# A change to a kernel

A Trainium2 kernel in raw Bass. Each change is traced through the code before it is run; then its result is given, and at the end why.

## The inputs

From the reference program:

~~~python
kernel_name = 'mk_audio_tower_d4_tok_audfeat512_r4_869778'
~~~

The reference program's inputs, by name, type and shape:

~~~text
x: float32 [4, 750, 128]
L0_tok_W: float32 [128, 640]
L0_tok_b: float32 [128]
L0_tok_gamma: float32 [128]
L0_tok_beta: float32 [128]
L0_attn_W_qkv: float32 [128, 256]
L0_attn_gn_qkv_scale: float32 [256]
L0_attn_gn_qkv_bias: float32 [256]
L0_attn_rel_emb: float32 [32, 511]
L0_attn_gn_out_scale: float32 [128]
L0_attn_gn_out_bias: float32 [128]
L0_ffn_rc_w1: float32 [128, 128, 3]
L0_ffn_rc_b1: float32 [128]
L0_ffn_rc_w2: float32 [10, 128, 3]
L0_ffn_rc_b2: float32 [10]
L0_ffn_sh_w1: float32 [512, 128, 9]
L0_ffn_sh_b1: float32 [512]
L0_ffn_sh_w2: float32 [128, 512, 1]
L0_ffn_sh_b2: float32 [128]
L0_ffn_e_w1: float32 [10, 128, 512]
L0_ffn_e_b1: float32 [10, 512]
L0_ffn_e_w2: float32 [10, 512, 128]
L0_ffn_e_b2: float32 [10, 128]
L0_ffn_ln_g: float32 [128]
L0_ffn_ln_b: float32 [128]
L1_attn_Wq: float32 [128, 128]
L1_attn_bq: float32 [128]
L1_attn_Wk: float32 [128, 128]
L1_attn_bk: float32 [128]
L1_ffn_attn_w: float32 [128, 1]
L1_ffn_attn_b: float32 [1]
L1_ffn_gate_w: float32 [128, 8]
L1_ffn_gate_b: float32 [8]
L1_ffn_w1: float32 [8, 128, 512]
L1_ffn_b1: float32 [8, 512]
L1_ffn_w2: float32 [8, 512, 128]
L1_ffn_b2: float32 [8, 128]
L2_attn_W1: float32 [128, 10]
L2_attn_W2: float32 [10, 128]
L2_ffn_router_w: float32 [128, 8]
L2_ffn_router_b: float32 [8]
L2_ffn_Wi: float32 [8, 128, 512]
L2_ffn_Wh: float32 [8, 128, 512]
L2_ffn_b: float32 [8, 512]
L2_ffn_Wo: float32 [8, 128, 128]
L2_ffn_bo: float32 [8, 128]
L3_attn_Wl: float32 [16, 128, 128]
L3_attn_bl: float32 [16, 128]
L3_attn_Wq: float32 [16, 128, 32]
L3_attn_Wk: float32 [16, 128, 32]
L3_attn_Wv: float32 [16, 128, 32]
L3_attn_Wo: float32 [128, 512]
L3_attn_bo: float32 [128]
L3_ffn_Wg: float32 [128, 8]
L3_ffn_W1: float32 [8, 128, 512]
L3_ffn_b1: float32 [8, 512]
L3_ffn_W2: float32 [8, 512, 128]
L3_ffn_b2: float32 [8, 128]
L3_ffn_ln_g: float32 [128]
L3_ffn_ln_b: float32 [128]
L3_ffn_out_g: float32 [128]
L3_ffn_out_b: float32 [128]
~~~

## The kernel

This version passes the check below. Parts that the changes do not touch are left out, as marked.

~~~python
from contextlib import ExitStack
import numpy as np
import concourse.bass as bass
from concourse import mybir
ALU = mybir.AluOpType
ACT = mybir.ActivationFunctionType
AX = mybir.AxisListType
F32 = mybir.dt.float32
BF16 = mybir.dt.bfloat16
U32 = mybir.dt.uint32
F32R = mybir.dt.float32r
P = 128
B = 4
# ... lines 14 to 22 left out
LP = TILES * P
LEAD = 8
ZW = LEAD + B * LP
BANK = 512
class Chain:
    def __init__(self, eng, sem, turn=0, per_turn=0):
        self.eng, self.sem, self.base, self.per_turn, self.n = eng, sem, turn * per_turn, per_turn, 0
    def link(self, ins):
        self.n += 1
        ins.then_inc(self.sem, 1)
        self.eng.wait_ge(self.sem, self.base + self.n)
# ... lines 34 to 37 left out
class Alloc:
# ... lines 39 to 51 left out
    def sb(self, name, shape, dt=F32):
        return self.ctx.enter_context(self.nc.sbuf_tensor(f"{self.stage}_{name}", shape, dt))
    def ps(self, name, shape, dt=F32):
        return self.ctx.enter_context(self.nc.psum_tensor(f"{self.stage}_{name}", shape, dt))
    def sem(self, name):
        self.used.append(self.ctx.enter_context(self.nc.semaphore(f"{self.stage}_{name}")))
        return self.used[-1]
    def sems(self, name, n):
        return [self.sem(f"{name}{i}") for i in range(n)]
# ... lines 61 to 64 left out
def load_constants(nc, io, K):
    with ExitStack() as ctx:
# ... lines 67 to 69 left out
        filled = a.sem("filled")
# ... lines 71 to 82 left out
        def _(dve):
            nc.vector.memset(K["avg_sel"][:], 0.0).then_inc(cleared, 1)
            nc.vector.memset(K["spread_sel"][:], 0.0).then_inc(cleared, 1)
            nc.vector.memset(K["zT"][:], 0.0).then_inc(filled, 1)
# ... lines 87 to 94 stand in the diff
        w = a.sb("w", [P, CONTEXT, P])
        cols = a.sb("cols", [P, 3])
        stats = a.sb("stats", [P, 2 * B * 6])
        mv = a.sb("mv", [P, 2])
# ... lines 99 to 104 stand in the diff
        @block.sync
        def _(sp):
# ... lines 107 to 112 stand in the diff
            pe.wait_ge(x_in, 16)
            with pe.Fori(0, B) as b:
                for half in range(2):
                    pe.wait_ge(acc_used, b * 2 + half + 1)
# ... lines 117 to 122 left out
        def _(act):
# ... lines 124 to 127 left out
                    act.wait_ge(conv_done, b * 2 + half + 1)
                    nc.scalar.activation(h_chunk(hT, b, half), acc[half][:, 0:HALF], ACT.Relu,
                                         bias=cols[:, 0:1]).then_inc(acc_used, 1)
            act.wait_ge(var_done, 1)
# ... lines 132 to 137 stand in the diff
                    nc.vector.bn_stats(stats[:, bass.ds(b * 12 + half * 6, 6)],
                                       h_chunk(hT, b, half)).then_inc(y_done, 1)
            dve.wait_ge(y_done, 2 * B)
            nc.vector.bn_aggr(mv[:], stats[:]).then_inc(var_done, 1)
            dve.wait_ge(var_done, 1)
            dve.wait_ge(sd_done, 1)
            c = Chain(dve, chain)
# ... lines 145 to 147 left out
            c.link(nc.vector.tensor_tensor(s[:, 3:4], cols[:, 2:3], s[:, 3:4], ALU.subtract))
            c.link(nc.vector.tensor_scalar(hT[:], hT[:], s[:, 2:3], s[:, 3:4], ALU.mult, ALU.add))
def layer_norm(nc, K, name, src="hT", affine_d=None, add=False, out=None, ahead=()):
# ... lines 151 to 154 left out
    def x_chunk(c):
        b, half = CHUNKS[c]
        return z_chunk(zT, b, half) if src == "zT" else h_chunk(hT if src == "hT" else src, b, half)
    with ExitStack() as ctx:
# ... lines 159 to 227 left out
        def _(act):
# ... lines 229 to 231 left out
            def copies(c):
                nc.scalar.copy(dev[c][:], d[c % D][:, 0:HALF]).then_inc(act_copied, 1)
# ... lines 234 to 285 left out
STAGES = {}
AHEAD = {}
def audio_tower(nc, io, out, scratch):
    with ExitStack() as ctx:
        a = Alloc(nc, ctx, "tower")
        K = {
            "ident": a.sb("ident", [P, P]),
            "mean_all": a.sb("mean_all", [P, P]),
            "center": a.sb("center", [P, P]),
            "avg_sel": a.sb("avg_sel", [P, 2, 32]),
            "spread_sel": a.sb("spread_sel", [P, 2, P]),
# ... lines 297 to 304 left out
        K["gathered"] = a.sems("gathered", B)
        K["scattered3"] = a.sems("scattered3_", 2)
        K["first_back"] = a.sem("first_back")
        K["second_back"] = a.sems("second_back", B)
        ahead_in = a.sems("ahead_in", len(STAGES))
        load_constants(nc, io, K)
        for n in range(len(STAGES)):
            with ExitStack() as ctx_n:
                early = Alloc(nc, ctx_n, f"early{n}")
                K["ahead"] = [early.sb(f"w{i}", shape) for i, (shape, _) in enumerate(AHEAD.get(n, ()))]
                K["ahead_in"] = ahead_in[n]
                if n > 0:
# ... lines 317 to 323 stand in the diff
PAIRS = B * HEADS0
REL_L = 256
REL = 2 * REL_L - 2
FAR = L - 1 - REL
SKEW_TILES = REL // P + 1
SKEW_W = [REL - P * t for t in range(SKEW_TILES)]
SKEW_PAD = [-(-w // P) * P for w in SKEW_W]
SKEW_ROW = BANK + P
QUARTER = (L + 3) // 4
QUARTERS = (0, QUARTER, HALF, HALF + QUARTER - 1)
LEFT_PART = (0, 0, 1, 1, 0, 2)
RIGHT_PART = (0, 1, 0, 1, 2, 0)
NPART = len(LEFT_PART)
def split3(nc, c, parts, src, rest, done):
    c.link(nc.vector.tensor_copy(parts[0], src))
    c.link(nc.vector.tensor_tensor(rest, src, parts[0], ALU.subtract))
    c.link(nc.vector.tensor_copy(parts[1], rest))
    c.link(nc.vector.tensor_tensor(rest, rest, parts[1], ALU.subtract))
    nc.vector.tensor_copy(parts[2], rest).then_inc(done, 1)
HIGH_BITS = 0xFFFFF000
def split2(nc, dve, src, masked, hi, lo, high, n):
    nc.vector.tensor_scalar(masked.bitcast(U32), src.bitcast(U32), HIGH_BITS, None, ALU.bitwise_and).then_inc(high, 1)
    dve.wait_ge(high, n)
    nc.vector.tensor_copy(hi, masked)
    return nc.vector.tensor_tensor(lo, src, masked, ALU.subtract)
# ... lines 349 to 354 left out
class GroupNorm:
# ... lines 356 to 363 left out
    def dve(self, nc, dve, c, x, n):
# ... lines 365 to 371 left out
        c.link(nc.vector.tensor_tensor(w[:, 2:3], w[:, 0:1], g[:, 0:1], ALU.subtract))
# ... lines 373 to 378 left out
        nc.vector.tensor_tensor(w[:, 7:8], self.cols[:, 1:2], w[:, 7:8], ALU.subtract).then_inc(self.affine_ready, 1)
# ... lines 380 to 387 left out
def rel_projection(nc, io, K, scratch, v_tok, rel96, relv):
    zT = K["zT"]
    lhs_d, rhs_d = scratch["rel_lhs"], scratch["rel_rhs"]
    with ExitStack() as ctx:
        a = Alloc(nc, ctx, "relproj")
        w, cols, gavg, relv_col = K["ahead"]
        w_in = K["ahead_in"]
        rel16 = a.sb("rel16", [2 * QD, BANK])
# ... lines 396 to 402 stand in the diff
        v = [a.sb(f"v{i}", [P, LP]) for i in range(2)]
        stats = [a.sb(f"stats{i}", [P, 12]) for i in range(2)]
        work = [a.sb(f"work{i}", [P, 8]) for i in range(2)]
        RING = 3
        x_ps = [a.ps(f"x_ps{i}", [P, 2 * BANK]) for i in range(RING)]
        g_ps = [a.ps(f"g_ps{i}", [P, BANK]) for i in range(2)]
        def group_cols(i):
# ... lines 410 to 446 stand in the diff
            def project(i):
                b, j = i // 2, i % 2
                if i >= RING and (i - RING) % 2 == 0:
                    pe.wait_ge(norm_done, i - RING + 1)
                elif i >= RING:
                    pe.wait_ge(turn_used, (i - RING) // 2 + 1)
                x = x_ps[i % RING]
                nc.tensor.matmul(x[:, 0:BANK], w[:, j, :], zT[:, b * LP + LEAD:b * LP + LEAD + BANK], start=True, stop=True)
                nc.tensor.matmul(x[:, BANK:L], w[:, j, :], zT[:, b * LP + LEAD + BANK:b * LP + LEAD + L],
                                 start=True, stop=True).then_inc(proj_done, 1)
# ... lines 457 to 462 left out
            def turn(b):
                pe.wait_ge(norm_done, 2 * b + 2)
                for t in range(TILES):
# ... lines 466 to 472 stand in the diff
                if 1 <= i <= 2 * B:
                    groups(i - 1)
                if i >= 3 and i % 2 == 1:
                    turn((i - 3) // 2)
        @block.scalar
        def _(act):
            def apply(i):
                b, j = i // 2, i % 2
                act.wait_ge(g_var, i + 1)
                nc.scalar.activation(work[i % 2][:, 4:5], group_cols(i)[:, 1:2], ACT.Sqrt, bias=K["eps4"][:, 0:1]).then_inc(sd_done, 1)
# ... lines 483 to 489 stand in the diff
                                     bias=work[i % 2][:, 7:8], scale=work[i % 2][:, 6:7]).then_inc(norm_done, 1)
            def keep(b):
# ... lines 492 to 516 stand in the diff
                dve.wait_ge(rel_in, 48)
                once_chain.link(nc.vector.tensor_scalar(relc[:], rel16[:], rel16[:, REL:REL + 1], None, ALU.subtract))
                split3(nc, once_chain, [relp[:, i, :] for i in range(3)], relc[:], rel16[:], rel_split)
                for t in range(SKEW_TILES):
                    once_chain.link(nc.vector.tensor_tensor(relv[:, t, :], relv[:, t, :], relv0[:], ALU.subtract))
            def moments(i):
                x, st = x_ps[i % RING], stats[i % 2]
                dve.wait_ge(proj_done, i + 1)
                c.link(nc.vector.bn_stats(st[:, 0:6], x[:, 0:HALF]))
                c.link(nc.vector.bn_stats(st[:, 6:12], x[:, HALF:L]))
                if i >= 2:
                    dve.wait_ge(norm_done, i - 1)
                nc.vector.bn_aggr(work[i % 2][:, 0:2], st[:]).then_inc(mean_in, 1)
                dve.wait_ge(mean_in, i + 1)
            def deviation(i):
                wk, g = work[i % 2], group_cols(i)
                dve.wait_ge(g_mean, i + 1)
                c.link(nc.vector.tensor_tensor(wk[:, 2:3], wk[:, 0:1], g[:, 0:1], ALU.subtract))
                nc.vector.scalar_tensor_tensor(out=wk[:, 3:4], in0=wk[:, 2:3], scalar=wk[:, 2:3], in1=wk[:, 1:2],
                                               op0=ALU.mult, op1=ALU.add).then_inc(spread_in, 1)
            def affine(i):
                wk, g, col = work[i % 2], group_cols(i), cols[:, i % 2, :]
                dve.wait_ge(sd_done, i + 1)
                c.link(nc.vector.reciprocal(wk[:, 5:6], wk[:, 4:5]))
# ... lines 541 to 578 stand in the diff
        self.n, self.slot, self.turn = m * 2 + k, k % 2, m + k // 2
        self.first = isinstance(m, int) and self.n == 0
        self.early = isinstance(m, int) and self.n < 2
def rel_attention(nc, io, K, scratch, v_tok, rel96, relv, caus, caus_in):
    with ExitStack() as ctx:
        a = Alloc(nc, ctx, "rel")
        lhs = [a.sb(f"lhs{i}", [2 * NPART * QD, LP], BF16) for i in range(2)]
        rhs = [a.sb(f"rhs{i}", [NPART * QD, LP], BF16) for i in range(2)]
        r_sb = [a.sb(f"r_sb{i}", [P, SKEW_TILES, BANK]) for i in range(2)]
        bias = [[a.sb(f"bias{i}_{t}", [P, SKEW_W[t]]) for t in range(SKEW_TILES)] for i in range(2)]
        probs = [a.sb(f"probs{i}", [P, TILES, LP]) for i in range(2)]
        shear = [[a.sb(f"shear{i}_{t}", [P, SKEW_PAD[t]]) for t in range(SKEW_TILES)] for i in range(2)]
        probsT = [a.sb(f"probsT{i}", [P, TILES, LP]) for i in range(2)]
        shearT = a.sb("shearT", [P, SKEW_TILES, BANK])
        v_pad = [a.sb(f"v_pad{i}", [P, TILES, 2 * HD]) for i in range(2)]
        relv_pad = [a.sb(f"relv_pad{i}", [P, SKEW_TILES, 2 * HD]) for i in range(2)]
# ... lines 595 to 602 left out
        in_sem = a.sems("pair_in", 2)
        bias_out = [a.sems(f"bias_out{i}_", SKEW_TILES) for i in range(2)]
        bias_in = [a.sems(f"bias_in{i}_", SKEW_TILES) for i in range(2)]
        probs_out, shear_in = a.sems("probs_out", 2), a.sems("shear_in", 2)
        t_copied = a.sems("t_copied", 2)
# ... lines 608 to 611 left out
        NS, T = SKEW_TILES, TILES
# ... lines 613 to 629 left out
        def sheared(name, slot, t, step, width):
            rows = scratch[name]
            at = (slot * SKEW_TILES + t) * P * SKEW_ROW
            return bass.AP(rows.tensor, rows.offset + at, [[step, P], [1, width]])
        def copy_turned(eng, copy, pair, t, i):
# ... lines 635 to 638 left out
            copy(probsT[pair.slot][:, j0:j0 + T // 2, t * P:(t + 1) * P],
                 t_ps[i][:, 0:T // 2 * P].rearrange("p (j i) -> p j i", i=P)).then_inc(t_copied[i], 1)
        @block.sync
        def _(sp):
            def store_probs(now, t):
                sp.wait_ge(scaled, now.n * T + t + 1)
                sp.dma_start(scratch["rel_probs"][now.slot, t, :, 0:SKEW_W[t]],
                             probs[now.slot][:, t, L - SKEW_W[t]:L]).then_inc(probs_out[now.slot], 16)
            def load_bias(new, old, t):
# ... lines 648 to 651 left out
                sp.dma_start(bias[new.slot][t][:], sheared("rel_bias", new.slot, t, SKEW_ROW - 1, SKEW_W[t])
# ... lines 653 to 659 left out
            def body(new, now, old):
# ... lines 661 to 663 left out
                for t in range(NS):
                    if new is not None:
# ... lines 666 to 669 left out
                        sp.dma_start(scratch["rel_bias"][new.slot, t, :, 0:SKEW_W[t]], r_sb[new.slot][:, t, 0:SKEW_W[t]]
# ... lines 671 to 681 left out
                if now is not None:
# ... lines 683 to 686 left out
                    for t in range(NS):
                        sp.dma_start(shear[now.slot][t][:], sheared("rel_probs", now.slot, t, SKEW_ROW + 1, SKEW_PAD[t])
# ... lines 689 to 691 left out
            for dst, src in zip(caus, ("caus_wl", "caus_bl", "caus_wqkv", "caus_wo", "caus_bo")):
                sp.dma_start(dst[:], io[src]).then_inc(caus_in, 16)
# ... lines 694 to 713 left out
        def _(pe):
# ... lines 715 to 724 left out
            def scores(now, t):
# ... lines 726 to 728 left out
                for c0, c1 in ((0, BANK), (BANK, L)):
                    first = L
                    mm = nc.tensor.matmul(s_ps[i][:, c0:c1], lhs[now.slot][0:NPART * QD, t * P:(t + 1) * P],
# ... lines 732 to 804 left out
        def _(act):
# ... lines 806 to 808 left out
            def copy_position(new, old, t):
# ... lines 810 to 813 left out
                nc.scalar.copy(r_sb[new.slot][:, t, 0:SKEW_W[t]], x_ps[:, 0:SKEW_W[t]]).then_inc(r_copied, 1)
            def body(new, now, old):
# ... lines 816 to 819 left out
                for t in range(T):
                    pair, tile = turning(now, old, t)
                    if pair is not None:
                        if t < LAG:
                            copy_turned(act, nc.scalar.copy, pair, tile, 0)
                        copy_turned(act, nc.scalar.copy, pair, tile, 1)
# ... lines 826 to 836 left out
                    if old is not None and LAG <= t < NS + LAG:
# ... lines 838 to 842 left out
                        nc.scalar.copy(shearT[:, 0:n, k * P:(k + 1) * P],
# ... lines 844 to 892 left out
def rel_output(nc, io, K, scratch, caus, caus_in):
    hT = K["hT"]
    with ExitStack() as ctx:
# ... lines 896 to 912 left out
        w_in, scaled, added, chain, stat, mean_in, g_mean, spread_in, g_var, sd_done, affine_ready = (a.sem(n) for n in (
            "w_in", "scaled", "added", "chain", "stat", "mean_in", "g_mean", "spread_in", "g_var", "sd_done", "affine_ready"))
        o_in = a.sems("o_in", B)
# ... lines 916 to 964 left out
        def _(dve):
# ... lines 966 to 980 left out
            c = Chain(dve, chain)
            dve.wait_ge(g_mean, 1)
            c.link(nc.vector.tensor_tensor(off[:].unsqueeze(2), mv[:, :, 0:1], g_ps[:, 0:B].unsqueeze(2), ALU.subtract))
# ... lines 984 to 1001 left out
def stage1(nc, io, K, scratch):
    with ExitStack() as ctx:
        a = Alloc(nc, ctx, "stage1")
        v_tok = a.sb("v_tok", [P, TILES, PAIRS * HD])
        rel96 = a.sb("rel96", [2 * NPART * QD, BANK], BF16)
# ... lines 1007 to 1014 stand in the diff
        caus = (a.sb("wl", [P, HEADS3, P]), a.sb("bl", [P, HEADS3]), a.sb("wqkv", [P, HEADS3, 3 * D3]),
                a.sb("wo", [P, GROUPS, P]), a.sb("bo", [P, 1]))
        caus_in = a.sem("caus_in")
# ... lines 1018 to 1020 left out
STAGES[1] = stage1
# ... lines 1022 to 1025 left out
def stage1_layout(f):
    chan = np.arange(2 * P).reshape(HEADS0, 4, QD)
    qk = np.concatenate([chan[:, 0].ravel(), chan[:, 1].ravel()])
# ... lines 1029 to 1033 left out
    relq, relk, relv = rel[:QD], rel[QD:2 * QD], rel[2 * QD:]
    return {
        "rel_w": np.stack([f["L0_attn_W_qkv"][:, qk], f["L0_attn_W_qkv"][:, v]], 1),
        "rel_gn": np.stack([gn[qk], gn[v]], 1),
# ... lines 1038 to 1041 left out
        "relv": relv[:, rev].T.reshape(SKEW_TILES, P, HD).transpose(1, 0, 2),
        "relv0": np.broadcast_to(relv[:, REL], (P, HD)),
        "relv_col": np.tile(relv[:, REL], HEADS0)[:, None],
# ... lines 1045 to 1049 left out
def top2_gates(nc, K, a, block, lg, lg_ready, E, gates, pack, pack_ps, packT, gates_d):
# ... lines 1051 to 1058 left out
    iota_in, found, diff_ready, exp_ready, packed, turned, copied, chain = (a.sem(f"top2_{n}") for n in (
        "iota_in", "found", "diff_ready", "exp_ready", "packed", "turned", "copied", "chain"))
# ... lines 1061 to 1074 left out
    def _(dve):
        c = Chain(dve, chain)
# ... lines 1077 to 1083 left out
        nc.vector.tensor_tensor(g[:, 0, :].unsqueeze(2), best[:, :, 1:2], best[:, :, 0:1], ALU.subtract).then_inc(diff_ready, 1)
# ... lines 1085 to 1104 left out
        for b in range(B):
            dve.wait_ge(turned, b + 1)
            nc.vector.tensor_copy(packT[:, b * LP:(b + 1) * LP], pack_ps[0:W, 0:LP]).then_inc(copied, 1)
    @block.tensor
    def _(pe):
        pe.wait_ge(packed, 1)
        for b in range(B):
# ... lines 1112 to 1115 left out
            mm.then_inc(turned, 1)
def experts(nc, K, scratch, name, E, kind, weights, b2, gates_d, y, z_parts):
    zT = K["zT"]
    with ExitStack() as ctx:
# ... lines 1120 to 1132 left out
        w_in = a.sems("w_in", 2)
        rows_in, b_full, y_set, h_full, ex_done, low_done, h_done, o_full, y_done, part_done, high, w_split = (
            a.sem(n) for n in ("rows_in", "b_full", "y_set", "h_full", "ex_done", "low_done", "h_done", "o_full", "y_done",
                               "part_done", "high", "w_split"))
# ... lines 1137 to 1193 left out
        def _(act):
            for c in range(NCH):
                act.wait_ge(b_full, c + 1)
                nc.scalar.copy(yc(c), o_ps[c % 2][:, 0:HALF]).then_inc(y_set, 1)
            with act.Fori(0, E // 2) as m:
                for i in range(PAIR):
                    s = i // NCH
                    if kind != "elu":
                        act.wait_ge(o_full, m * PAIR + (i + 1))
                    for j in range(HJ):
                        act.wait_ge(h_full, m * (PAIR * HJ) + (i * HJ + j + 1))
                        b1 = w[s][:, 2 * HID + j:2 * HID + j + 1]
                        if kind == "elu":
                            nc.scalar.activation(ex[j][:], h_ps[j][:, 0:HALF], ACT.Exp, bias=b1).then_inc(ex_done, 1)
                        else:
                            nc.scalar.activation(hid[i % 2][:, j, :], h_ps[j][:, 0:HALF], kind, bias=b1).then_inc(h_done, 1)
        @block.vector
        def _(dve):
# ... lines 1212 to 1214 left out
            def split_weights(s, loads, n):
                dve.wait_ge(w_in[s], loads)
                dve.wait_ge(w_split, n)
                split2(nc, dve, w[s][:, 0:HID], masked[:, 0:HID], wh[s][:], wl[s][:], high, n + 1).then_inc(w_split, 1)
            split2(nc, dve, zT[:], masked[:], z_parts[0], z_parts[1], high, 1).then_inc(w_split, 1)
# ... lines 1220 to 1230 left out
            with dve.Fori(0, E // 2) as m:
                for i in range(PAIR):
                    s = i // NCH
                    if kind == "elu":
# ... lines 1235 to 1256 left out
ZERO_ROWS = 22
def conv_router(nc, io, K, best, at, xs):
    zT = K["zT"]
    with ExitStack() as ctx:
# ... lines 1261 to 1265 left out
        zeros = a.sb("zeros", [P, ZERO_ROWS * P])
        c_ps = [a.ps(f"c_ps{i}", [P, BANK]) for i in range(2)]
        l_ps = a.ps("l_ps", [P, TILES, E0])
        filled, zeroed, xs_zero, conv_done, rc_done, l_done, lg_ready, best_ready, found = (a.sem(n) for n in (
            "filled", "zeroed", "xs_zero", "conv_done", "rc_done", "l_done", "lg_ready", "best_ready", "found"))
        block = ctx.enter_context(nc.Block())
        @block.sync
        def _(sp):
            sp.wait_ge(zeroed, 1)
            n = 0
            for store, blocks in zip(xs, (NB0, LIST3)):
                per = blocks * SLOT // P
                rows = store.rearrange("(p q) d -> p (q d)", q=per)
                for q in range(0, per, ZERO_ROWS):
                    cols = slice(q * P, min(q + ZERO_ROWS, per) * P)
                    sp.dma_start(rows[:, cols], zeros[:, 0:cols.stop - cols.start]).then_inc(xs_zero, 16)
# ... lines 1282 to 1312 left out
        def _(dve):
            dve.sem_inc(lg_ready, 1)
            nc.vector.memset(rc[:], 0.0).then_inc(filled, 1)
            nc.vector.memset(zeros[:], 0.0).then_inc(zeroed, 1)
# ... lines 1317 to 1329 left out
def sorted_experts(nc, io, K, best, at, y, xs, ys):
# ... lines 1331 to 1335 left out
    W_BUFS, X_BUFS, Y_BUFS = 4, 4, 3
    PIECE = ZW // B
    with ExitStack() as ctx:
# ... lines 1339 to 1359 left out
        prior = a.sb("prior", [P, E, E])
# ... lines 1361 to 1377 left out
        w_in, consts_in, high, z_split, w_split, z_full, z_tok_ready, diff_ready, exp_ready, chain = (
            a.sem(n) for n in ("sh_in", "consts_in", "high", "z_split", "w_split", "z_full", "z_tok_ready", "diff_ready",
                               "exp_ready", "chain"))
# ... lines 1381 to 1385 left out
        w1_in = a.sems("w1_in", 3)
        ew_in = a.sems("ew_in", W_BUFS)
        x_in = a.sems("x_in", X_BUFS)
        ys_out = a.sems("ys_out", Y_BUFS)
# ... lines 1390 to 1393 left out
        before = sort_c[:, o:o + E * E].rearrange("p (e f) -> p e f", e=E)
# ... lines 1395 to 1405 left out
        def _(sp):
# ... lines 1407 to 1412 left out
            for dst, src in ((w2, "sh_w2"), (b1, "sh_b1"), (b2, "sh_b2")):
                sp.dma_start(dst[:], io[src]).then_inc(w_in, 16)
# ... lines 1415 to 1420 left out
            def load_rows(n):
                if n >= X_BUFS:
                    sp.wait_ge(x_full, n - X_BUFS + 1)
                sp.dma_start(x[n % X_BUFS][:], block_rows(xs, n)).then_inc(x_in[n % X_BUFS], 16)
# ... lines 1425 to 1461 left out
        def _(pe):
# ... lines 1463 to 1500 left out
            def turn(n):
                pe.wait_ge(x_in[n % X_BUFS], 16 * (n // X_BUFS + 1))
# ... lines 1503 to 1563 left out
        def _(act):
            act.sem_inc(h_done, HJ)
            for n in range(TOK_TILES // 4):
                act.wait_ge(z_full, n + 1)
                nc.scalar.copy(z_tok[:, 4 * n:4 * n + 4, :], tr[n % 2][:].rearrange("p (t d) -> p t d", d=P)).then_inc(z_tok_ready, 1)
# ... lines 1569 to 1580 left out
            def rows(n):
# ... lines 1582 to 1584 left out
                nc.scalar.copy(xT[n % 2][:], tr[n % 2][:, 0:SLOT]).then_inc(xT_ready, 1)
# ... lines 1586 to 1603 left out
        def _(dve):
            c = Chain(dve, chain)
            dve.sem_inc(y_done, 2)
            splits = [0]
            def split(src, temp, hi, lo, done):
                splits[0] += 1
                split2(nc, dve, src, temp, hi, lo, high, splits[0]).then_inc(done, 1)
# ... lines 1611 to 1616 left out
            nc.vector.tensor_tensor(g[:, 0, :].unsqueeze(2), best[:, :, 1:2], best[:, :, 0:1], ALU.subtract).then_inc(diff_ready, 1)
# ... lines 1618 to 1720 left out
def stage2(nc, io, K, scratch):
    xs, xs_b = (nc.dram_tensor(f"moe_xs{i}", (n * SLOT, P), F32, kind="Internal").ap() for i, n in enumerate((NB0, LIST3)))
    ys, ys_b = (nc.dram_tensor(f"moe_ys{i}", (n * SLOT, P), F32, kind="Internal").ap() for i, n in enumerate((NB0, LIST3)))
    scratch["xs"] = xs[0:LIST3 * SLOT, :], xs_b
    scratch["ys"] = ys[0:LIST3 * SLOT, :], ys_b
    with ExitStack() as ctx:
# ... lines 1727 to 1732 left out
        layer_norm(nc, K, "ln_ffn0", src=y, affine_d=(io["ln_ffn0_g"], io["ln_ffn0_b"]), add=True)
STAGES[2] = stage2
# ... lines 1735 to 1740 left out
def sort_layout(E):
    NB = block_count(E)
    thresholds = np.broadcast_to(np.arange(SLOTS_MAX) * SLOT, (E, SLOTS_MAX))
    before = np.where(np.arange(E)[None, :] < np.arange(E)[:, None], SLOT, 0)
    starts = np.broadcast_to((np.arange(NB) * SLOT)[:, None], (NB, E))
    iota = np.broadcast_to(np.arange(E), (TOK_TILES, E))
    row = np.concatenate([v.reshape(-1) for v in (thresholds, before, starts, iota)]).astype(np.float32)
    return np.broadcast_to(row, (P, row.size))
SORT_COLS = {E0: E0 * SLOTS_MAX + E0 * E0 + NB0 * E0 + TOK_TILES * E0}
def spread_scale(g):
    out = np.zeros((P, 2, P), np.float32)
# ... lines 1752 to 1804 left out
def listed_experts(nc, io, K, keep, y, xs, ys):
# ... lines 1806 to 1809 left out
    BUFS = 4
    LOOPED = (NB - 3) // BUFS
    with ExitStack() as ctx:
# ... lines 1813 to 1828 left out
        prior = a.sb("prior", [P, 2, E, E])
# ... lines 1830 to 1845 left out
        wg_in, consts_in, l_full, lg_ready, best_ready, found, diff_ready, exp_ready, chain = (a.sem(n) for n in (
            "wg_in", "consts_in", "l_full", "lg_ready", "best_ready", "found", "diff_ready", "exp_ready", "chain"))
# ... lines 1848 to 1851 left out
        w_in = a.sems("w_in", BUFS)
        x_in = a.sems("x_in", BUFS)
        ys_out = a.sems("ys_out", BUFS)
# ... lines 1855 to 1859 left out
        before = sort_c[:, o:o + E * E].rearrange("p (e f) -> p e f", e=E)
# ... lines 1861 to 1876 left out
        def _(sp):
# ... lines 1878 to 1886 left out
            def load_rows(n):
# ... lines 1888 to 1891 left out
                sp.dma_start(x[n % BUFS][:], block_rows(xs, n)).then_inc(x_in[n % BUFS], 16)
# ... lines 1893 to 1931 left out
        def _(pe):
# ... lines 1933 to 1954 left out
            def turn(n, s, slot, loads):
                pe.wait_ge(x_in[slot], loads)
# ... lines 1957 to 2013 left out
        def _(act):
            act.sem_inc(hid_ready, 4)
            for n in range(TOK_TILES // 4):
                act.wait_ge(z_full, n + 1)
                nc.scalar.copy(z_tok[:, 4 * n:4 * n + 4, :], tr[n % 2][:].rearrange("p (t d) -> p t d", d=P)).then_inc(z_tok_ready, 1)
# ... lines 2019 to 2032 left out
        def _(dve):
            c = Chain(dve, chain)
# ... lines 2035 to 2048 left out
            nc.vector.tensor_tensor(g[:, 0, :].unsqueeze(2), best[:, :, 1:2], best[:, :, 0:1], ALU.subtract).then_inc(diff_ready, 1)
# ... lines 2050 to 2123 left out
def stage8(nc, io, K, scratch):
    with ExitStack() as ctx:
# ... lines 2126 to 2136 left out
        layer_norm(nc, K, "ln_in3", affine_d=(io["ln_in3_g"], io["ln_in3_b"]), src="zT")
        listed_experts(nc, io, K, keep, y, scratch["xs"], scratch["ys"])
        layer_norm(nc, K, "ln_out3", src=y, affine_d=(io["ln_out3_g"], io["ln_out3_b"]), add=True, out=scratch["out"])
STAGES[8] = stage8
SORT3_COLS = E3 * SLOTS_MAX + E3 * E3 + NB3 * E3 + TOK_TILES * E3
def sort_layout3():
    thresholds = np.broadcast_to(np.arange(SLOTS_MAX) * SLOT, (E3, SLOTS_MAX))
    before = np.where(np.arange(E3)[None, :] < np.arange(E3)[:, None], SLOT, 0)
    starts = np.broadcast_to((np.arange(NB3) % LIST3 * SLOT)[:, None], (NB3, E3))
    iota = np.broadcast_to(np.arange(E3), (TOK_TILES, E3))
    row = np.concatenate([v.reshape(-1) for v in (thresholds, before, starts, iota)]).astype(np.float32)
    return np.broadcast_to(row, (P, row.size))
# ... lines 2149 to 2159 left out
def dense_attention(nc, io, K, name, b_name, scale, row_tiles, rows):
    hT, zT = K["hT"], K["zT"]
    with ExitStack() as ctx:
# ... lines 2163 to 2165 left out
        R = row_tiles * P // 2 - P // 2 + rows
# ... lines 2167 to 2170 left out
        qk = [a.sb(f"qk{j}", [R, B, LP]) for j in range(2)]
# ... lines 2172 to 2188 left out
        def _(pe):
# ... lines 2190 to 2204 left out
            def scores(n):
# ... lines 2206 to 2212 left out
                for c in range(2):
                    at = c * (P // 2) if row_tiles == 2 else 0
                    mm = nc.tensor.matmul(s_ps[n % 2][:, c, 0:HALF], qk[0][at:at + rows, b, t * P:(t + 1) * P],
                                          qk[1][at:at + rows, b, c * HALF:(c + 1) * HALF], start=True, stop=True,
# ... lines 2217 to 2253 left out
        def _(act):
            def take(b):
                for j in range(2):
                    for half in range(2):
                        act.wait_ge(p_full, b * 4 + j * 2 + half + 1)
                        nc.scalar.activation(qk[j][:, b, half * HALF:(half + 1) * HALF], o_ps[half][0:R, 0:HALF], ACT.Identity,
# ... lines 2260 to 2266 left out
            def copy_turned(n):
                if n >= TURNED:
                    act.wait_ge(o_full, n - TURNED + 1)
                for i in range(2):
                    act.wait_ge(t_full, n * 2 + i + 1)
                    nc.scalar.copy(probsT[n % TURNED][:, i * HB:(i + 1) * HB, :],
# ... lines 2273 to 2284 left out
        def _(dve):
# ... lines 2286 to 2305 left out
            for x in [p[:, L:LP] for p in probs] + [qk[0][:, :, L:LP]]:
# ... lines 2307 to 2325 left out
STAGES[3] = lambda nc, io, K, scratch: dense_attention(nc, io, K, "attn1", "attn1_b", float(P) ** -0.5, 1, P)
AHEAD[3] = (([P, 2, P], lambda io, scratch: io["attn1_w"]), ([P, 2], lambda io, scratch: io["attn1_b"]))
AHEAD[5] = (([P, 2, P // 2 + P // 4], lambda io, scratch: io["attn2_w"]),)
STAGES[5] = lambda nc, io, K, scratch: dense_attention(nc, io, K, "attn2", None, 512.0 ** -0.5, 2, P // 4)
def dense_attention_layout(f):
    low = np.stack([f["L2_attn_W1"], f["L2_attn_W2"].T], 1)
    spread = np.zeros((P, 2, P // 2 + P // 4), low.dtype)
    for at in (0, P // 2):
        spread[:, :, at:at + low.shape[2]] = low
# ... lines 2335 to 2341 left out
def pooled_gates(nc, io, K, weight_cols, expert_at):
    zT = K["zT"]
    with ExitStack() as ctx:
        a = Alloc(nc, ctx, "pool")
        S = 3
# ... lines 2347 to 2368 left out
        s_full, top_ready, shift_ready, exp_done, prod_ready, summed, pooled_ready, g_full, gexp_in, gexp_done, wts_ready, w_full, chain, filled, aw_ready, picks, copied = (
            a.sem(n) for n in ("s_full", "top_ready", "shift_ready", "exp_done", "prod_ready", "summed", "pooled_ready",
                               "g_full", "gexp_in", "gexp_done", "wts_ready", "w_full", "chain", "filled", "aw_ready", "picks", "copied"))
# ... lines 2372 to 2405 left out
        def _(dve):
# ... lines 2407 to 2409 left out
            def maximum(b):
# ... lines 2411 to 2413 left out
                nc.vector.scalar_tensor_tensor(out=shift[:, b:b + 1], in0=top[:, b:b + 1], scalar=ab[:, 0:1], in1=ab[:, 0:1],
                                               op0=ALU.subtract, op1=ALU.add).then_inc(shift_ready, 1)
# ... lines 2416 to 2426 left out
            c = Chain(dve, chain)
# ... lines 2428 to 2434 left out
            nc.vector.tensor_tensor(g[:], g[:], gmax[:, :].unsqueeze(2).to_broadcast([1, B, E1]), ALU.subtract).then_inc(gexp_in, 1)
# ... lines 2436 to 2454 left out
def picked_experts(nc, io, K, weight_cols, expert_at):
    hT, zT = K["hT"], K["zT"]
    with ExitStack() as ctx:
# ... lines 2458 to 2464 left out
        w_in = a.sems("w_in", 2)
# ... lines 2466 to 2537 left out
STAGES[4] = stage4
# ... lines 2539 to 2564 left out
def recurrent_experts(nc, io, K, gates_d):
    hT, zT = K["hT"], K["zT"]
    with ExitStack() as ctx:
# ... lines 2568 to 2570 left out
        rows = [[a.sb(f"row{i}_{r}", [P, (s1 - s0) * LP]) for r, (s0, s1) in enumerate(SLOT_STEPS)] for i in range(2)]
# ... lines 2572 to 2589 left out
        w_in, w_first = a.sems("w_in", 2), a.sems("w_first", 2)
# ... lines 2591 to 2593 left out
        (rows_in, b_full, b_added, squashed, start_chain, start_ready, bias_full, bias_ready,
         xm_ready, g_full, g_read, c_ready, tc_ready, h_ready, v_ready, st_done, hw_ready, o_full, y_done,
         chain, w_high_done, w_split, z_high_done, z_split) = (a.sem(n) for n in names)
# ... lines 2597 to 2627 left out
        def row(e, r, s, i):
# ... lines 2629 to 2715 left out
        def _(act):
            act.wait_ge(rows_in, 32 + B * 16)
            for n, (g, kind) in enumerate(((0, ACT.Sigmoid), (2, ACT.Tanh), (3, ACT.Sigmoid))):
                nc.scalar.activation(start[:, n, :].unsqueeze(2), bias[:, :, g:g + 1], kind).then_inc(squashed, 1)
# ... lines 2720 to 2759 left out
        def _(dve):
# ... lines 2761 to 2794 left out
            def states(x):
# ... lines 2796 to 2805 left out
                if s == 0:
                    for kk in range(2):
                        nc.vector.scalar_tensor_tensor(out=cell[e % 2][kk][i][:], in0=cell0[i][:], scalar=C0[:, e:e + 1],
                                                       in1=row(e, kk, 0, i), op0=ALU.subtract, op1=ALU.mult).then_inc(v_ready, 1)
                    dve.wait_ge(st_done, x + 1)
                    for kk in range(2):
                        nc.vector.scalar_tensor_tensor(out=state[e % 2][kk][i][:], in0=h[:], scalar=H0[:, e:e + 1],
                                                       in1=row(e, kk, 0, i), op0=ALU.subtract, op1=ALU.mult).then_inc(h_ready, 1)
                    weigh(x, h[:], row(e, 2, 0, i)).then_inc(hw_ready, 1)
# ... lines 2815 to 2824 left out
                elif k is None:
                    dve.wait_ge(st_done, x + 1)
                    weigh(x, h[:], row(e, 2, s, i)).then_inc(hw_ready, 1)
# ... lines 2828 to 2877 left out
STAGES[6] = stage6
# ... lines 2879 to 2924 left out
def causal_attention(nc, io, K, scratch):
    hT, zT = K["hT"], K["zT"]
    with ExitStack() as ctx:
        a = Alloc(nc, ctx, "caus")
        T = TILES
        K_S, K_T = 3 * D3, 3 * D3 + 2
# ... lines 2931 to 2953 left out
        a_free = a.sems("a_free", 3)
        nm_in, moved = a.sems("nm_in", 2), a.sems("moved", 2)
# ... lines 2956 to 3003 left out
        def _(sp):
            sp.dma_start(mask32[:], io["causal_masks"]).then_inc(masks_in, 16)
            sp.wait_ge(rows_filled, 6)
            for n in range(-2, TURNS3):
                if has(n):
# ... lines 3009 to 3011 left out
                    for part in range(2):
                        row = K_S + part
# ... lines 3014 to 3023 left out
        def _(pe):
            def project_qk(n, side, half):
                b, g = batch_group(n)
                bank = ring.wait_free(pe, ("qk", n, side, half))
# ... lines 3028 to 3047 left out
            def row_scores(n, i):
# ... lines 3049 to 3054 left out
                bank = ring.wait_free(pe, ("row", n, i))
# ... lines 3056 to 3143 left out
        def _(act):
# ... lines 3145 to 3159 left out
            def empty_maxima(n):
# ... lines 3161 to 3164 left out
                nc.scalar.copy(nmT[:], bank[0:2 * HPG * T, 0:P]).then_inc(ring.free(key), 1)
            def empty_values(n, piece):
# ... lines 3167 to 3170 left out
                nc.scalar.copy(o_sb[:, c0:c1], o_ps[:, c0:c1]).then_inc(o_copied, 1)
            def empty_sums(n, piece):
# ... lines 3173 to 3177 left out
                nc.scalar.copy(su[:, c0:c1], bank[:, 0:c1 - c0]).then_inc(ring.free(key), 1)
# ... lines 3179 to 3217 left out
        def _(dve):
# ... lines 3219 to 3237 left out
            def split_maxima(n):
                for i in range(3):
                    ring.wait_emptied(dve, ("row", n, NI - 1 - i))
# ... lines 3241 to 3247 left out
                nc.vector.tensor_tensor(nmp[:, 1, :, :], nmp[:, 1, :, :], nmp[:, 0, :, :], ALU.subtract).then_inc(nm_ready, 1)
            def split_qk(n):
                for side in range(2):
                    ring.wait_emptied(dve, ("qk", n, side, 1))
                    ring.wait_emptied(dve, ("qk", n, side, 0))
                    nc.vector.tensor_scalar(xh[side][:].bitcast(U32), x[side][:].bitcast(U32), HIGH_BITS, None,
                                            ALU.bitwise_and).then_inc(high, 1)
                    dve.wait_ge(high, n * 2 + side + 1)
                    nc.vector.tensor_tensor(x[side][:], x[side][:], xh[side][:], ALU.subtract).then_inc(lo_ready, 1)
# ... lines 3257 to 3299 left out
STAGES[7] = stage7
# ... lines 3301 to 3316 left out
    io = {
        "ident": np.eye(P, dtype=np.float32),
        "mean_all": np.full((P, P), 1.0 / P, np.float32),
        "center": (np.eye(P) - 1.0 / P).astype(np.float32),
        "avg_rows": np.repeat(np.eye(GROUP_MAX, dtype=np.float32)[None] / P, P, 0),
        "spread_rows": np.repeat(np.eye(GROUP_MAX, dtype=np.float32)[:, :, None], P, 2),
# ... lines 3323 to 3335 left out
    arrays, io = {}, {}
    for name, v in laid_out(inputs).items():
        arrays[f"in_{name}"] = v
        io[name] = nc.dram_tensor(f"in_{name}", v.shape, mybir.dt.from_np(v.dtype), kind="ExternalInput").ap()
    out = nc.dram_tensor("out_h", (P, B * L), F32, kind="ExternalOutput").ap()
    scratch = {}
# ... lines 3342 to 3344 left out
~~~

## The check

Each version is built for the chip and then run in the instruction-level simulator with its race detector on. The run must end, and the outputs must be finite and agree with the reference within bounds. A version can fail by a data race, a semaphore race, a deadlock, NaN or inf, wrong values, a read of memory that it has not written, or a refusal by the build. The simulator fills memory that was never written with NaN and refuses most reads of bytes that still belong to an earlier tile. The race detector takes semaphore waits and drains, with what follows from them, as order. Queue order serves between TensorE's matmuls and transposes, except in the row-tile case below; on another engine it does not order a compute instruction's write after an earlier compute instruction's read, whatever the distance. It also counts as data races, when nothing orders them, two engines on one PSUM bank and 32-partition quadrant, reads included; two matmuls from different row tiles of one tiling mode into one bank and quadrant; and two Pool instructions in which different Q7 cores both read or both write the same 16 partitions, the cores being counted from each operand's start partition. A wait on an engine's compute instruction covers its earlier compute instructions. Most reads of SBUF or PSUM bytes last written under another tensor's name are refused, padding included.

## Change 1, to the kernel above

~~~diff
--- before.py
+++ after.py
@@ -87,8 +87,10 @@
             nc.vector.memset(K["eps5"][:], 1e-5).then_inc(filled, 1)
             nc.vector.memset(K["eps4"][:], 1e-4).then_inc(filled, 1)
             dve.wait_ge(filled, 3)
-def token_conv(nc, io, K):
+def token_conv(nc, io, K, scratch):
     hT = K["hT"]
+    scratch["rel_bias"] = nc.dram_tensor("rel_bias", (2, SKEW_TILES, P, SKEW_ROW), F32, kind="Internal").ap()
+    scratch["rel_probs"] = nc.dram_tensor("rel_probs", (2, SKEW_TILES, P, SKEW_ROW), F32, kind="Internal").ap()
     with ExitStack() as ctx:
         a = Alloc(nc, ctx, "tok")
         x = a.sb("x", [P, B * S_IN])
@@ -99,6 +101,8 @@
         s = a.sb("s", [P, 4])
         acc = [a.ps(f"acc{i}", [P, BANK]) for i in range(2)]
         x_in, w_in = a.sem("x_in"), a.sem("w_in")
+        filled, zeroed = a.sem("filled"), a.sem("zeroed")
+        zeros = a.sb("zeros", [P, SKEW_ROW])
         conv_done, acc_used, y_done, var_done, sd_done, chain = (a.sem(n) for n in (
             "conv_done", "acc_used", "y_done", "var_done", "sd_done", "chain"))
         block = ctx.enter_context(nc.Block())
@@ -107,6 +111,13 @@
             sp.dma_start(w[:], io["tok_w"]).then_inc(w_in, 16)
             sp.dma_start(cols[:], io["tok_cols"]).then_inc(w_in, 16)
             sp.dma_start(x[:], io["x"]).then_inc(x_in, 16)
+            sp.wait_ge(filled, 1)
+            sp.wait_ge(x_in, 16)
+            for name in ("rel_bias", "rel_probs"):
+                for slot in range(2):
+                    for t in range(SKEW_TILES):
+                        sp.dma_start(scratch[name][slot, t], zeros[:]).then_inc(zeroed, 16)
+            sp.wait_ge(zeroed, 4 * SKEW_TILES * 16)
         @block.tensor
         def _(pe):
             pe.wait_ge(w_in, 32)
@@ -132,6 +143,7 @@
             nc.scalar.activation(s[:, 0:1], mv[:, 1:2], ACT.Sqrt, bias=K["eps5"][:, 0:1]).then_inc(sd_done, 1)
         @block.vector
         def _(dve):
+            nc.vector.memset(zeros[:], 0.0).then_inc(filled, 1)
             with dve.Fori(0, B) as b:
                 for half in range(2):
                     dve.wait_ge(acc_used, b * 2 + half + 3)
@@ -317,7 +329,7 @@
                     sources = [source(io, scratch) for _, source in AHEAD.get(n, ())]
                     layer_norm(nc, K, f"ln{n}", ahead=list(zip(K["ahead"], sources)))
                 STAGES[n](nc, io, K, scratch)
-STAGES[0] = lambda nc, io, K, scratch: token_conv(nc, io, K)
+STAGES[0] = token_conv
 HEADS0 = 8
 HD = P // HEADS0
 QD = HD // 2
@@ -396,7 +408,6 @@
         relc = a.sb("relc", [2 * QD, BANK])
         relp = a.sb("relp", [2 * QD, 3, BANK], BF16)
         relv0 = a.sb("relv0", [P, HD])
-        zeros = a.sb("zeros", [P, SKEW_ROW])
         qk = [a.sb(f"qk{i}", [P, LP]) for i in range(2)]
         rest = a.sb("rest", [P, LP])
         parts = [a.sb(f"parts{i}", [P, 3, LP], BF16) for i in range(2)]
@@ -410,37 +421,34 @@
             return g_ps[i % 2][:, 0:2]
         def turned_cols(b):
             return x_ps[(2 * b + 1) % RING]
-        proj_done, norm_done, split_done, turned, turn_used, chain, filled, rel_in, rel_split, zeroed, rel_stacked, once = (
-            a.sem(n) for n in ("proj_done", "norm_done", "split_done", "turned", "turn_used", "chain",
-                               "filled", "rel_in", "rel_split", "zeroed", "rel_stacked", "once"))
+        proj_done, norm_done, rest_done, turned, turn_used, chain, filled, rel_in, rel_split, rel_stacked, once = (
+            a.sem(n) for n in ("proj_done", "norm_done", "rest_done", "turned", "turn_used", "chain",
+                               "filled", "rel_in", "rel_split", "rel_stacked", "once"))
         stat, mean_in, g_mean, spread_in, g_var, sd_done, affine_ready = (a.sem(n) for n in (
             "stat", "mean_in", "g_mean", "spread_in", "g_var", "sd_done", "affine_ready"))
-        stacked = a.sems("stacked", 2)
+        stacked, cast_done = a.sems("stacked", 2), a.sems("cast_done", 3)
         block = ctx.enter_context(nc.Block())
         @block.sync
         def _(sp):
             sp.dma_start(rel16[:], io["rel16"]).then_inc(rel_in, 16)
             sp.dma_start(relv[:], io["relv"]).then_inc(rel_in, 16)
             sp.dma_start(relv0[:], io["relv0"]).then_inc(rel_in, 16)
+            for b in range(B):
+                stored_left = [(s, row, src) for s in range(NPART) for row, src in ((s, 0), (s + NPART, 1))]
+                for p in range(3):
+                    sp.wait_ge(cast_done[p], b + 1)
+                    for s, row, src in stored_left:
+                        if LEFT_PART[s] == p:
+                            sp.dma_start(lhs_d[b * HEADS0:(b + 1) * HEADS0, row * QD:row * QD + QD, :],
+                                         parts[b % 2][src * 64:src * 64 + 64, p, :]).then_inc(stacked[b % 2], 16)
             sp.wait_ge(rel_split, 1)
             for side in range(2):
                 for s in range(NPART):
                     row = (side * NPART + s) * QD
                     sp.dma_start(rel96[row:row + QD, :], relp[side * QD:side * QD + QD, RIGHT_PART[s], :]
                                  ).then_inc(rel_stacked, 16)
-            zero_at = [(name, slot, t) for name in ("rel_bias", "rel_probs") for slot in range(2) for t in range(SKEW_TILES)]
-            sp.wait_ge(filled, 5)
-            for b in range(B):
-                for name, slot, t in zero_at[b::B]:
-                    sp.dma_start(scratch[name][slot, t], zeros[:]).then_inc(zeroed, 16)
-                sp.wait_ge(split_done, b + 1)
-                for s in range(NPART):
-                    for row, src in ((s, 0), (s + NPART, 1)):
-                        sp.dma_start(lhs_d[b * HEADS0:(b + 1) * HEADS0, row * QD:row * QD + QD, :],
-                                     parts[b % 2][src * 64:src * 64 + 64, LEFT_PART[s], :]).then_inc(stacked[b % 2], 16)
             for i in range(2):
                 sp.wait_ge(stacked[i], B // 2 * 3 * NPART * 16)
-            sp.wait_ge(zeroed, len(zero_at) * 16)
             sp.wait_ge(rel_stacked, 2 * NPART * 16)
         @block.tensor
         def _(pe):
@@ -466,7 +474,7 @@
                     mm = nc.tensor.transpose(turned_cols(b)[:, t * P:(t + 1) * P], v[b % 2][:, t * P:(t + 1) * P], K["ident"][:])
                 mm.then_inc(turned, 1)
             pe.wait_ge(w_in, 64)
-            pe.wait_ge(filled, 5)
+            pe.wait_ge(filled, 4)
             for i in range(2 * B + 2):
                 if i < 2 * B:
                     project(i)
@@ -483,7 +491,7 @@
                 act.wait_ge(affine_ready, i + 1)
                 if b >= 2:
                     if j == 0:
-                        act.wait_ge(split_done, b - 1)
+                        act.wait_ge(rest_done, 2 * (b - 1) - 1)
                     else:
                         act.wait_ge(turned, b - 1)
                 nc.scalar.activation((qk, v)[j][b % 2][:, 0:L], x_ps[i % RING][:, 0:L], ACT.Identity,
@@ -492,25 +500,37 @@
                 act.wait_ge(turned, b + 1)
                 nc.scalar.copy(v_tok[:, :, b * P:(b + 1) * P],
                                turned_cols(b)[:, 0:LP].rearrange("p (t c) -> p t c", t=TILES)).then_inc(turn_used, 1)
+            def cast(b, p):
+                if p == 0:
+                    act.wait_ge(norm_done, 2 * b + 1)
+                    if b >= 2:
+                        act.wait_ge(stacked[b % 2], b // 2 * 3 * NPART * 16)
+                else:
+                    act.wait_ge(rest_done, 2 * b + p)
+                nc.scalar.copy(parts[b % 2][:, p, :], (qk[b % 2] if p == 0 else rest)[:]).then_inc(cast_done[p], 1)
             def store(b):
-                act.wait_ge(split_done, b + 1)
+                act.wait_ge(cast_done[2], b + 1)
                 for s in range(NPART):
                     act.dma_start(rhs_d[b * HEADS0:(b + 1) * HEADS0, s * QD:s * QD + QD, :],
                                   parts[b % 2][64:128, RIGHT_PART[s], :]).then_inc(stacked[b % 2], 16)
-            act.wait_ge(filled, 5)
+            act.wait_ge(filled, 4)
             for i in range(2 * B + 3):
                 if i >= 3 and i % 2 == 1 and (i - 3) // 2 < B:
                     keep((i - 3) // 2)
                 if i < 2 * B:
                     apply(i)
-                if i >= 4 and i % 2 == 0 and (i - 4) // 2 < B:
-                    store((i - 4) // 2)
+                if i % 2 == 0 and i // 2 < B:
+                    cast(i // 2, 0)
+                if i % 2 == 1 and i // 2 < B:
+                    cast(i // 2, 1)
+                if i >= 2 and i % 2 == 0 and (i - 2) // 2 < B:
+                    cast((i - 2) // 2, 2)
+                    store((i - 2) // 2)
         @block.vector
         def _(dve):
             for x in qk + v:
                 nc.vector.memset(x[:, L:LP], 0.0).then_inc(filled, 1)
-            nc.vector.memset(zeros[:], 0.0).then_inc(filled, 1)
-            dve.wait_ge(filled, 5)
+            dve.wait_ge(filled, 4)
             once_chain = Chain(dve, once)
             c = Chain(dve, chain)
             def relative():
@@ -541,38 +561,28 @@
                 c.link(nc.vector.tensor_tensor(wk[:, 6:7], wk[:, 5:6], col[:, 0:1], ALU.mult))
                 c.link(nc.vector.tensor_tensor(wk[:, 7:8], wk[:, 6:7], g[:, 0:1], ALU.mult))
                 nc.vector.tensor_tensor(wk[:, 7:8], col[:, 1:2], wk[:, 7:8], ALU.subtract).then_inc(affine_ready, 1)
-            def high(b):
-                dve.wait_ge(norm_done, 2 * b + 1)
-                if b >= 2:
-                    dve.wait_ge(stacked[b % 2], b // 2 * 3 * NPART * 16)
-                c.link(nc.vector.tensor_copy(parts[b % 2][:, 0, :], qk[b % 2][:]))
-                c.link(nc.vector.tensor_tensor(rest[:], qk[b % 2][:], parts[b % 2][:, 0, :], ALU.subtract))
-            def middle(b):
-                c.link(nc.vector.tensor_copy(parts[b % 2][:, 1, :], rest[:]))
-            def low(b):
-                c.link(nc.vector.tensor_tensor(rest[:], rest[:], parts[b % 2][:, 1, :], ALU.subtract))
-            def last(b):
-                nc.vector.tensor_copy(parts[b % 2][:, 2, :], rest[:]).then_inc(split_done, 1)
-                dve.wait_ge(split_done, b + 1)
+            def remainder(b, p):
+                dve.wait_ge(cast_done[p], b + 1)
+                if p == 0 and b > 0:
+                    dve.wait_ge(cast_done[2], b)
+                if p == 1:
+                    dve.wait_ge(rest_done, 2 * b + 1)
+                nc.vector.tensor_tensor(rest[:], (qk[b % 2] if p == 0 else rest)[:], parts[b % 2][:, p, :],
+                                        ALU.subtract).then_inc(rest_done, 1)
             dve.wait_ge(w_in, 64)
             c.link(nc.vector.tensor_tensor(cols[:, 1, 1:2], cols[:, 1, 1:2], relv_col[:], ALU.add))
             for i in range(2 * B + 2):
                 b, j = i // 2, i % 2
                 if i < 2 * B:
                     moments(i)
-                if b > 0 and j == 0:
-                    high(b - 1)
-                if b > 0 and j == 1:
-                    low(b - 1)
+                if i % 2 == 1 and i // 2 < B:
+                    remainder(i // 2, 0)
+                if i >= 2 and i % 2 == 0:
+                    remainder((i - 2) // 2, 1)
                 if i < 2 * B:
                     deviation(i)
-                if b > 0 and j == 0:
-                    middle(b - 1)
-                if b > 0 and j == 1:
-                    last(b - 1)
-                if i < 2 * B:
                     affine(i)
-                if i == 0:
+                if i == 2 * B - 2:
                     relative()
 class Turn:
     def __init__(self, m, k):
@@ -1007,8 +1017,6 @@
         relv = a.sb("relv", [P, SKEW_TILES, HD])
         scratch["rel_lhs"] = nc.dram_tensor("rel_lhs", (PAIRS, 2 * NPART * QD, LP), BF16, kind="Internal").ap()
         scratch["rel_rhs"] = nc.dram_tensor("rel_rhs", (PAIRS, NPART * QD, LP), BF16, kind="Internal").ap()
-        scratch["rel_bias"] = nc.dram_tensor("rel_bias", (2, SKEW_TILES, P, SKEW_ROW), F32, kind="Internal").ap()
-        scratch["rel_probs"] = nc.dram_tensor("rel_probs", (2, SKEW_TILES, P, SKEW_ROW), F32, kind="Internal").ap()
         scratch["rel_out"] = nc.dram_tensor("rel_out", (PAIRS // 2, 2 * HD, L), F32, kind="Internal").ap()
         scratch["caus_merged"] = nc.dram_tensor("merged_d", (P, GROUPS, WM), F32, kind="Internal").ap()
         scratch["caus_shift"] = nc.dram_tensor("shift_d", (P, 1), F32, kind="Internal").ap()
~~~

### Trace

1. Hunks in the diff's order.
- `token_conv` gains `scratch` and creates DRAM tensors `rel_bias` and `rel_probs`.
- It gains `filled`, `zeroed` and SBUF `zeros` [P, SKEW_ROW].
- SP gains 16 zeroing DMAs and their waits; DVE gains a memset ahead of its loop.
- `STAGES[0] = token_conv`.
- `rel_projection` loses `zeros`, `split_done` and `zeroed`, and gains `rest_done` and three `cast_done`.
- SP stores the lhs part by part, before the rel96 stores.
- `filled` waits fall from 5 to 4 on PE, ACT and DVE; `apply` waits on `rest_done`.
- ACT gains `cast(b, p)`, and `store` moves two trips earlier.
- DVE loses high/middle/low/last and gains `remainder`; `relative()` moves to i = 6.
- `stage1` loses the two DRAM tensors.

2. Names and sizes in `token_conv`. The caller `STAGES[n](nc, io, K, scratch)` passes four arguments, matching the new signature. REL = 510, so SKEW_TILES = 4 and SKEW_ROW = 640. Both globals are set before the call runs. `zeros` is 2560 bytes per partition; the total cannot be formed and the growth is small.

3. Zeroing. DVE: `nc.vector.memset(zeros[:], 0.0).then_inc(filled, 1)`. SP: `sp.wait_ge(filled, 1)`, then 2·2·4 = 16 DMAs of +16, total 256; the final wait is 4·4·16 = 256. Is `zeros` released while a DMA still reads it? The full count is awaited before the SP body ends, and the Trainium skill's DMA page says only the full count means all data landed. Later stages read `rel_bias` and `rel_probs` under the same DRAM names, after these writes. This closes.

4. `filled` in `rel_projection`. `for x in qk + v` makes four memsets, and all three waits are 4. The tails qk[:, L:LP], which `cast` reads in full width, are written before ACT starts.

5. ACT cast 0. `cast(b,0)` at i = 2b waits `norm_done >= 2b + 1`, which is exactly the increment of `apply(2b)`, so the same-engine read after write of qk is ordered. It writes parts[b%2][:,0,:]. For b = 2 it waits stacked[0] >= 1·3·6·16 = 288. Per b, SP issues 12 DMAs and ACT 6, so 18·16 = 288. Can increments of b = 2 help meet that wait? No: the b = 2 DMAs wait for cast_done >= 3, which follows it. The final SP wait of 576 matches two b per slot.

6. Is the DVE's earlier read of parts 0 ordered before that write? `remainder(0,0)` increments rest_done to 1. `apply(4)` waited 2·(2−1)−1 = 1 earlier on ACT. That wait also protects qk[0] from overwrite: both readers, cast(0,0) (through cast_done[0]) and remainder(0,0), precede it. For b = 3 the wait is 3, which is remainder(1,0). Closed.

7. `rest`, first trips. DVE i = 1: remainder(0,0) waits cast_done[0] >= 1, writes rest, rest_done = 1. ACT i = 1: cast(0,1) waits 2·0+1 = 1, reads rest, cast_done[1] = 1. DVE i = 2: remainder(0,1) waits cast_done[1] >= 1 and rest_done >= 1, updates rest in place, rest_done = 2. ACT i = 2: cast(0,2) waits 2. DVE i = 3: remainder(1,0) waits cast_done[0] >= 2 and cast_done[2] >= 1, so ACT's last read of rest precedes the overwrite, and DVE's own write is covered through rest_done. Last: remainder(3,1) at i = 8 gives rest_done = 8; cast(3,2) at ACT i = 8 waits 6+2 = 8.

8. Parts 1 and 2 at reuse. cast(2,1) follows the stacked wait of cast(2,0) on the same queue, so the DMA reads are finished. remainder(0,1) read parts 1 at rest_done = 2, and cast(2,1) waits 5. For parts 2, DMAs are the only readers. No unordered write remains here.

9. Could the loops lock? ACT trip 2b needs affine(2b), issued by DVE in trip 2b after remainder(b−1,1). That waits cast_done[1] >= b, from ACT trip 2b−1. ACT trip 2b−1 needs affine(2b−1), behind remainder(b−1,0), which needs cast(b−1,0) of ACT trip 2b−2 and cast_done[2] >= b−1, also from trip 2b−2. Every edge goes to an earlier trip or an earlier point of the same one. In trip 2b itself, cast(b−1,2) follows apply(2b) and waits for remainder(b−1,1), which DVE does before deviation(2b). No cycle there.

10. PE edges. project(4) waits turn_used >= 1, from keep(0) at ACT i = 3, ahead of apply(3). turn(0) at PE i = 3 comes after project(3) (norm_done >= 1) and groups(2), which needs DVE's trip 2: moments(2), remainder(0,1), deviation(2). remainder(0,1) needs cast(0,1) of ACT trip 1, already behind. project(7) waits norm_done >= 5, apply(4). The bodies of `groups` are left out; they are unchanged.

11. SP in order. For b = 0 it waits cast_done[0], [1], [2] at 1. cast(2,0) at ACT i = 4 needs SP's b = 0 stores, released by cast(0,2) at i = 2, and store(0), issued at i = 2. `sp.wait_ge(rel_split, 1)` now follows all lhs stores; `relative()` at DVE i = 6 needs only rel_in = 48 from SP's first three DMAs, so no loop joins them. rel96 and relv are consumed only after the block.

12. Coverage of stores. LEFT_PART (0,0,1,1,0,2) over p = 0..2 takes each s once, with rows s and s + 6: 12 stores as before, same sources. ACT `store(b)` waits cast_done[2] >= b + 1, which also covers the casts of parts 0 and 1.

13. Legality and values. The Trainium skill's ScalarE page lists a plain copy among what this engine runs, with fp32 compute; output is bf16 in SBUF. Each remainder subtracts the part actually stored, so rounding differences carry into the next part. `remainder` operands are all SBUF tensors starting at partition 0.

14. PSUM. The casts touch SBUF only, and moments/apply/turn keep their order on x_ps through proj_done, norm_done and turn_used. `affine(i)` still follows deviation(i) and waits sd_done.

15. Forecast. No fault was found. The riskiest access is remainder(b,0) overwriting the single `rest` while ACT may still read it; `dve.wait_ge(cast_done[2], b)` closes it. A pass is expected, with the left-out lines the residual risk.

Verdict before the run: it passes the check (chance of passing: 88 in 100).

### Result

The version passed the check. It also gave the right result on a Trainium2 chip.

## Why change 1 passed

A near version failed with a data race:

~~~text
RaceCondition: Single-core race (core 0)
READ(relproj_parts0) without proper synchronization with prior op WRITE(relproj_parts0) which is Activation instruction #32, but this READ is only synchronized with Activation instructions through #31. The current op is SDMA packets on HWDGE queue of SP (qSPDynamicHW) engines 0,1,2,3,4,5,6,7 (#44 on engine 0).
Prior Instruction I-670 : ACT TensorCopy wait:S[relproj_rest_done]>=2 out=[dt.bfloat16@relproj_parts0_set+1536:[[2304, 128], [1, 768]]] in=[dt.float32@relproj_rest_set:[[768, 128], [1, 768]]]  update:S[relproj_cast_done]++1
[cut]
~~~

From that version to this one (the hunks that bear on the fault; one other is left out):

~~~diff
--- before.py
+++ after.py
@@ -422,10 +422,10 @@
         def turned_cols(b):
             return x_ps[(2 * b + 1) % RING]
-        proj_done, norm_done, rest_done, turned, turn_used, chain, filled, rel_in, rel_split, cast_done, rel_stacked, once = (
+        proj_done, norm_done, rest_done, turned, turn_used, chain, filled, rel_in, rel_split, rel_stacked, once = (
             a.sem(n) for n in ("proj_done", "norm_done", "rest_done", "turned", "turn_used", "chain",
-                               "filled", "rel_in", "rel_split", "cast_done", "rel_stacked", "once"))
+                               "filled", "rel_in", "rel_split", "rel_stacked", "once"))
         stat, mean_in, g_mean, spread_in, g_var, sd_done, affine_ready = (a.sem(n) for n in (
             "stat", "mean_in", "g_mean", "spread_in", "g_var", "sd_done", "affine_ready"))
-        stacked = a.sems("stacked", 2)
+        stacked, cast_done = a.sems("stacked", 2), a.sems("cast_done", 3)
         block = ctx.enter_context(nc.Block())
         @block.sync
@@ -437,5 +437,5 @@
                 stored_left = [(s, row, src) for s in range(NPART) for row, src in ((s, 0), (s + NPART, 1))]
                 for p in range(3):
-                    sp.wait_ge(cast_done, 3 * b + p + 1)
+                    sp.wait_ge(cast_done[p], b + 1)
                     for s, row, src in stored_left:
                         if LEFT_PART[s] == p:
@@ -508,7 +508,7 @@
                 else:
                     act.wait_ge(rest_done, 2 * b + p)
-                nc.scalar.copy(parts[b % 2][:, p, :], (qk[b % 2] if p == 0 else rest)[:]).then_inc(cast_done, 1)
+                nc.scalar.copy(parts[b % 2][:, p, :], (qk[b % 2] if p == 0 else rest)[:]).then_inc(cast_done[p], 1)
             def store(b):
-                act.wait_ge(cast_done, 3 * b + 3)
+                act.wait_ge(cast_done[2], b + 1)
                 for s in range(NPART):
                     act.dma_start(rhs_d[b * HEADS0:(b + 1) * HEADS0, s * QD:s * QD + QD, :],
~~~

The weak place is the read of part 2 by the store DMAs. ACT's order at trip i = 2 is `cast(1, 0)` and then `cast(0, 2)`, so across all casts the increments run (0,0), (0,1), (1,0), (0,2).

In the near version every cast added to one `cast_done`. SP waited `3 * b + p + 1`, which is 3 for b = 0, p = 2. The third increment is `cast(1, 0)`, so the wait could end before `cast(0, 2)` had written.

The message shows this. The unsynchronised write is a copy into parts0 at +1536 (2·768, part 2) after `rest_done`>=2, which is `cast(0, 2)`. It is ACT #32, while the read was ordered only through #31, likely `cast(1, 0)`. The reader is a DMA on SP's queue.

In this version `then_inc(cast_done[p], 1)` and `sp.wait_ge(cast_done[p], b + 1)` give each part its own counter, raised only in order of b, so value b + 1 means exactly `cast(b, p)`. `store(b)` likewise waits on `cast_done[2]`; its old wait of 3·b + 3 was as early, but no run reports it.

The deciding rule, that a DMA needs a wait or a drain, or what follows from them, to order it after the write it reads, comes from the check's description, and the message shows it broken here; the order of increments comes from the code. The near version on a chip: not run.

The trace in hindsight. Steps 11 and 12 decide the case: SP waits `cast_done[0], [1], [2]` and `store(b)` waits `cast_done[2] >= b + 1`, so each part read is behind its own cast. Neither sets down that `cast(1, 0)` comes before `cast(0, 2)` on ACT, the order that the near version's wait of `3 * b + p + 1` gets wrong.

Step 15 named the overwrite of `rest` as the riskiest access; its line holds, but the near version's message concerns part 2 of parts0.

The recounts agree: 256, 288 and 576 increments, and `rest_done` ending at 8.

Step 10 rested partly on the left-out body of `groups`; the passing run found no deadlock there in the simulator, and the chip gave the right result.

To carry over. When a change moves copies to an engine that interleaves two iterations, list the increments of their shared semaphore in issue order, and check that each waited value is reached by the very copy whose bytes the waiting DMA reads, or by a later one on that engine.
